# A change to a kernel

A Trainium2 kernel in raw Bass. Each change is traced through the code before it is run; then its result is given, and at the end why.

## The inputs

From the reference program:

~~~python
kernel_name = 'mk_xattn_ffn_d1_seqx_r4_72a2ea'
~~~

The reference program's inputs, by name, type and shape:

~~~text
x: float32 [32, 128, 256]
ctx_1024: float32 [32, 128, 256]
L0_xattn_igate_kernel: float32 [768, 4]
L0_xattn_igate_bias: float32 [4]
L0_xattn_fgate_kernel: float32 [768, 4]
L0_xattn_fgate_bias: float32 [4]
L0_xattn_outnorm_scale: float32 [256]
L0_ffn_router_w: float32 [8, 256]
L0_ffn_w1: float32 [8, 256, 1024]
L0_ffn_w2: float32 [8, 1024, 256]
~~~

## The kernel

This version passes the check below. Parts that the changes do not touch are left out, as marked.

~~~python
from contextlib import ExitStack
import numpy as np
import concourse.bass as bass
from concourse import mybir
ALU = mybir.AluOpType
ACT = mybir.ActivationFunctionType
AX = mybir.AxisListType
F32, F16, BF16, I32 = mybir.dt.float32, mybir.dt.float16, mybir.dt.bfloat16, mybir.dt.int32
P = 128
NB, S, D = 32, 128, 256
NH, DH = 4, 64
NE, HID = 8, 1024
G = 4
NG = NB // G
NT = NB * S
CK = D // P
MK = HID // P
R = G * NH
FG = 32
PARTS = 3
KP = 32 * (PARTS - 1) + 32
ROW = D + 4
REGION = NT + P
RING = 3
TILES = -(-(2 * NT // P + NE - 1) // RING) * RING
SPARE = NE * REGION
PIECES = 2
WSCALE = 16.0
W1, W2 = CK * HID, MK * D
EPS = 1e-5
NEG = -1e30
C_IDENT = 0
C_W8 = C_IDENT + P
C_EBASE = C_W8 + NE
C_THR = C_EBASE + NE
C_TILE = C_THR + NB
C_TOK = C_TILE + TILES
# ... lines 38 to 42 left out
B_HMASK = B_HSEL + G * NH * P
B_TRI = B_HMASK + NH
B_ONES = B_TRI + P
C_BF = B_ONES + P
def after(eng, sem, value):
    if isinstance(value, int) and value <= 0:
        return
    eng.wait_ge(sem, value)
def apart(eng, sem):
    eng.sem_inc(sem, 1)
def build(nc, x, ctx_in, ig_k, ig_b, fg_k, fg_b, gamma, router_w, w1, w2, cf, cb, pad_rows, out):
    with ExitStack() as stack:
# ... lines 55 to 58 left out
        def sem(name):
            return stack.enter_context(nc.semaphore(name))
        rows = nc.dram_tensor("rows", (SPARE + P, ROW), F32, kind="Internal").ap()
        wsplit = nc.dram_tensor("wsplit", (NE, P, 2 * (W1 + W2)), F16, kind="Internal").ap()
        cst = sb("cst", [P, C_F32])
        cbf = sb("cbf", [P, C_BF], BF16)
        ident = cst[:, C_IDENT:C_IDENT + P]
        ident_h = sb("ident_h", [P, P], F16)
        tri_h = sb("tri_h", [P, P], F16)
        ones_h = sb("ones_h", [P, P], F16)
        pad = sb("pad", [P, ROW])
        gate_w = sb("gate_w", [P, 3 * CK, 2, NH])
        gate_wb = sb("gate_wb", [P, 2 * CK, G, FG + R])
        gate_b = sb("gate_b", [FG + R, 1])
# ... lines 73 to 76 left out
        xt = [sb(f"xt{p}", [P, G, D]) for p in range(2)]
        vt = [sb(f"vt{p}", [P, G, NH, DH + 1]) for p in range(2)]
        xn = sb("xn", [P, G, D])
        st1 = sb("st1", [P, G, 6])
        mv1 = sb("mv1", [P, G, 2])
# ... lines 82 to 109 left out
        x1 = [sb(f"x1_{p}", [P, G, D]) for p in range(2)]
# ... lines 111 to 114 left out
        xn2 = sb("xn2", [P, G, D])
# ... lines 116 to 143 left out
        tok = sb("tok", [P, G])
        wcv = [sb(f"wcv{p}", [P, 2 * (W1 + W2)], F16) for p in range(2)]
        wring = sb("wring", [P, RING, 2 * (W1 + W2)], F16)
        wst = [wring[:, p, :].bitcast(F32) for p in range(2)]
        te3 = xn2[:, :, :].rearrange("p r d -> p (r d)")[:, 0:NE * NB].rearrange("p (e j) -> p e j", e=NE)
        te = sb("te", [P, NE])
        ncnt = sb("ncnt", [P, NE])
# ... lines 151 to 158 left out
        chg = sb("chg", [P, TILES])
        tab = sb("tab", [P, 3, TILES], I32)
        padr = sb("padr", [P, NE], I32)
        xrow = [sb(f"xrow{i}", [P, ROW]) for i in range(RING)]
        free = dt_[0][:, :, :].rearrange("p a n -> p (a n)")
        xT = [free[:, D * i:D * (i + 1)].bitcast(F16).rearrange("p (j n) -> p j n", j=2 * CK) for i in range(RING)]
# ... lines 165 to 169 left out
        yc = free[:, D * RING:D * (RING + 1)]
        yo = [ct[1][:, :, :].rearrange("p a n -> p (a n)")[:, D * i:D * (i + 1)] for i in range(RING)]
# ... lines 172 to 174 left out
        TB, KB, DB = [T0, T1], [KE, KO], [DE, DO]
        VB = [UB, KE, KO, UB]
# ... lines 177 to 182 stand in the diff
        s_rwt = sem("router_transposed")
        s_rwc = sem("router_copied")
        s_x = [sem(f"x_loaded{p}") for p in range(2)]
        s_c = [sem(f"ctx_loaded{p}") for p in range(2)]
        s_xc = [sem(f"x_copied{p}") for p in range(2)]
        s_vc = sem("values_centred")
        s_wst = [sem(f"weights_loaded{p}") for p in range(2)]
        s_bn1 = sem("x_stats")
        s_mv1 = sem("x_mean_var")
        s_ve1 = sem("x_var_eps")
        s_rs1 = sem("x_rstd")
        s_xn = sem("x_normed")
# ... lines 195 to 224 left out
        s_tg = sem("head_gamma")
        s_x1 = sem("x1_ready")
# ... lines 227 to 242 left out
        s_cu = sem("count_steps")
# ... lines 244 to 248 left out
        s_meta = sem("row_meta")
        s_sc = [sem(f"rows_scattered{p}") for p in range(2)]
        s_w16 = sem("second_weights_scaled")
        s_wh1 = sem("first_weights_high")
# ... lines 253 to 261 stand in the diff
        s_wr1 = [sem(f"tile_first_weights{i}") for i in range(RING)]
        s_wr2 = [sem(f"tile_second_weights{i}") for i in range(RING)]
# ... lines 264 to 271 left out
        s_cw = sem("row_weight")
        s_yc = sem("out_cross_copied")
# ... lines 274 to 280 stand in the diff
                return (g, g % 2, g // 2) if 0 <= g < NG else None
            for t in range(-2, 2):
                step(*(group(t + i) for i in (2, 1, 0, -1, -2)))
            with eng.Fori(1, NG // 2 - 1) as q:
                even = [(2 * q + 2 * i, 0, q + i) for i in (1, 0, -1)]
                odd = [(2 * q + 2 * i + 1, 1, q + i) for i in (1, 0, -1)]
                step(even[0], odd[1], even[1], odd[2], even[2])
                step(odd[0], even[0], odd[1], even[1], odd[2])
            for t in range(NG - 2, NG + 2):
                step(*(group(t + i) for i in (2, 1, 0, -1, -2)))
        def tiles(eng, tile):
            for i in range(RING):
                tile(i, i, 0)
            with eng.Fori(1, TILES // RING - 1) as it:
                for i in range(RING):
                    tile(RING * it + i, i, it)
# ... lines 297 to 300 left out
        def _(sp):
            gk_i = ig_k.rearrange("(c p) h -> p c h", p=P)
            gk_f = fg_k.rearrange("(c p) h -> p c h", p=P)
            sp.dma_start(xt[0][:, :, :], x[0:G].rearrange("b p d -> p b d")).then_inc(s_x[0], 16)
            sp.dma_start(cst[:, :], cf).then_inc(s_cst, 16)
            sp.dma_start(gate_w[:, :, 0, :], gk_i).then_inc(s_cst, 16)
            sp.dma_start(gate_w[:, :, 1, :], gk_f).then_inc(s_cst, 16)
# ... lines 308 to 314 stand in the diff
                after(sp, s_xc[p], 16 * q)
                if isinstance(g, int) and g == 0:
                    return
                sp.dma_start(xt[p][:, :, :], x[bass.ds(g * G, G)].rearrange("b p d -> p b d")).then_inc(s_x[p], 16)
            def load_c(g, p, q):
                after(sp, s_tq, G * (g - 1))
                after(sp, s_vc, g - 1)
                sp.dma_start(ctn[p][:, :, :], ctx_in[bass.ds(g * G, G)].rearrange("b p d -> p b d")
                             ).then_inc(s_c[p], 16)
            def load_w(g, p, q):
                after(sp, s_wl1, g - 1)
                after(sp, s_wl2, g - 1)
                sp.dma_start(wst[p][:, 0:W1].rearrange("p (c n) -> p c n", c=CK),
                             w1[bass.ds(g, 1)].rearrange("o (c p) n -> p (o c) n", p=P)).then_inc(s_wst[p], 16)
                sp.dma_start(wst[p][:, W1:W1 + W2].rearrange("p (m n) -> p m n", m=MK),
                             w2[bass.ds(g, 1)].rearrange("o (m p) n -> p (o m) n", p=P)).then_inc(s_wst[p], 16)
            def copy_x(g, p, q):
                sp.wait_ge(s_x[p], 16 * (q + 1))
                apart(sp, s_apart["sp"])
                after(sp, s_xn2, G * (g - 1))
                apart(sp, s_apart["sp"])
# ... lines 336 to 347 stand in the diff
                    copy_x(*t)
                if k:
# ... lines 350 to 352 left out
                    load_w(*t)
                if l:
# ... lines 355 to 374 stand in the diff
                for half, s_free, s_loaded in ((0, s_h, s_wr1), (1, s_m2, s_wr2)):
                    after(sp, s_free, 2 * (i - RING + 1))
                    for part in range(PIECES):
# ... lines 378 to 383 stand in the diff
        def _(pe):
            pe.wait_ge(s_cst, N_CST)
            for c in range(CK):
# ... lines 387 to 395 stand in the diff
                if b < 2:
                    after(pe, s_rTc, 2 * (g - 3) + b + 1)
                if b == 0:
                    pe.wait_ge(s_c[p], 16 * (q + 1))
                for j in range(CK):
                    pe.transpose(TB[b % 2][:, j * P:(j + 1) * P], xn[:, b, j * P:(j + 1) * P], ident)
                for j in range(CK):
                    mm = pe.transpose(TB[b % 2][:, (CK + j) * P:(CK + j + 1) * P],
                                      ctn[p][:, b, j * P:(j + 1) * P], ident)
# ... lines 405 to 414 left out
            def neg_logd_turn(g, p, q):
                pe.wait_ge(s_gnm, g + 1)
                after(pe, s_qk, G * (min(g + 2, NG) if isinstance(g, int) else g + 2))
                apart(pe, s_apart["pe"])
                pe.transpose(T0[:, 0:R], gnm[:, :], ident[0:R, 0:R]).then_inc(s_nT, 1)
# ... lines 420 to 463 left out
            def router_turn(g, p, q, h):
# ... lines 465 to 470 left out
                for b2 in range(2):
                    for j in range(CK):
                        mm = pe.transpose(TB[h][:, (2 * b2 + j) * P:(2 * b2 + j + 1) * P],
                                          xn2[:, 2 * h + b2, j * P:(j + 1) * P], ident)
                mm.then_inc(s_rt, 1)
            def logits(g, p, q):
                after(pe, s_dt, 4 * (min(g + 2, NG) if isinstance(g, int) else g + 2) - 1)
# ... lines 478 to 483 left out
            def ranks(g, p, q):
                pe.wait_ge(s_msk, g + 1)
                after(pe, s_qk, G * (min(g + 4, NG) if isinstance(g, int) else g + 4))
                after(pe, s_cu, 2 * g)
                pe.matmul(RK, tri_h[:, :], msk[:, :, :], start=True, stop=False, skip_group_check=True)
                for n in range(1, G):
                    pe.matmul(RK[:, n * NE:], ones_h[:, :], msk[:, 0:G - n, :], start=False,
                              stop=False, skip_group_check=True)
                for b in range(G):
                    mm = pe.matmul(RK[:, b * NE:(b + 1) * NE], ones_h[:, :], cum[:, :], start=False,
                                   stop=(b == G - 1), skip_group_check=True)
                mm.then_inc(s_rank, 1)
            def step(k, n, t, m, l):
                if n:
                    turn(*n, 0)
                    turn(*n, 1)
                    gates(*n, 0)
# ... lines 501 to 506 stand in the diff
                    for h in range(2):
# ... lines 508 to 523 left out
                    logits(*m)
                if t:
# ... lines 526 to 532 stand in the diff
            def turn(i, k, it):
                pe.wait_ge(s_xr[k], 16 * (it + 1))
                after(pe, s_xtc, i)
                xr = xrow[k][:, :].bitcast(F16)
                for j in range(2 * CK):
                    mm = pe.transpose(xp[:, j * P:(j + 1) * P], xr[:, j * P:(j + 1) * P], ident_h[:, :])
                mm.then_inc(s_xtp, 1)
            def hidden(i, k, it, a):
                if a == 0:
                    pe.wait_ge(s_wr1[k], 16 * PIECES * (it + 1))
# ... lines 543 to 545 left out
                for m4 in range(4):
                    m = 4 * a + m4
                    o = HPS[a][:, m4 * P:(m4 + 1) * P]
                    for c in range(CK):
                        hi = wring[:, k, c * HID + m * P:c * HID + (m + 1) * P]
                        lo = wring[:, k, W1 + c * HID + m * P:W1 + c * HID + (m + 1) * P]
# ... lines 552 to 555 left out
            def output(i, k, it, a):
                if a == 0:
                    pe.wait_ge(s_wr2[k], 16 * PIECES * (it + 1))
# ... lines 559 to 562 left out
                for m4 in range(4):
                    w = 2 * W1 + (4 * a + m4) * 2 * D
                    pe.matmul(YP[k][:, 0:2 * D], gh[a][:, m4, :], wring[:, k, w:w + 2 * D],
                              start=(a == 0 and m4 == 0), stop=False, skip_group_check=True)
                    mm = pe.matmul(YP[k][:, D:2 * D], gl[a][:, m4, :], wring[:, k, w:w + D],
                                   start=False, stop=(a == 1 and m4 == 3), skip_group_check=True)
                mm.then_inc(s_m2, 1)
            def tile(i, k, it):
                hidden(i, k, it, 0)
                if not (isinstance(i, int) and i == 0):
                    output(i - 1, (k - 1) % RING, it, 1)
                hidden(i, k, it, 1)
                if not (isinstance(i, int) and i == TILES - 1):
                    turn(i + 1, (k + 1) % RING, it + (k + 1) // RING)
                output(i, k, it, 0)
            pe.wait_ge(s_slot, 2 * NG)
# ... lines 579 to 582 left out
        def _(act):
# ... lines 584 to 587 left out
                act.activation(qkT[p][:, b, :, :], TB[b % 2][:, :].rearrange("p (j n) -> p j n", j=2 * CK),
                               ACT.Copy).then_inc(s_qk, 1)
# ... lines 590 to 595 stand in the diff
                act.wait_ge(s_ge, g + 1)
                act.activation(gl_[:, :], ge[:, :], ACT.Ln, bias=1.0).then_inc(s_gl, 1)
# ... lines 598 to 606 left out
            def values(g, p, q, b):
# ... lines 608 to 612 left out
                hd = VB[b][:, 0:NH * (DH + 1)].rearrange("p (h d) -> p h d", h=NH)
                act.activation(u[:, NH * b:NH * (b + 1), :], hd, ACT.Copy).then_inc(s_u, 1)
                act.activation(sq[:, NH * b:NH * (b + 1), :], hd[:, :, 0:DH], ACT.Square).then_inc(s_sq, 1)
            def split_w1(g, p, q):
                after(act, s_wo[p], 16 * q)
                act.activation(wcv[p][:, 0:W1], wst[p][:, 0:W1], ACT.Copy, scale=WSCALE).then_inc(s_wh1, 1)
            def scale_w2(g, p, q):
                act.wait_ge(s_wst[p], 32 * (q + 1))
                act.activation(wst[p][:, W1:W1 + W2], wst[p][:, W1:W1 + W2], ACT.Copy, scale=WSCALE).then_inc(s_w16, 1)
            def split_w2(g, p, q):
                act.wait_ge(s_w16, g + 1)
                act.activation(wcv[p][:, 2 * W1:].rearrange("p (m k n) -> p m k n", m=MK, k=2)[:, :, 0, :],
                               wst[p][:, W1:W1 + W2].rearrange("p (m n) -> p m n", m=MK), ACT.Copy
                               ).then_inc(s_wh2, 1)
            def row_high(g, p, q):
                act.wait_ge(s_xn2, G * (g + 1))
                act.wait_ge(s_sc[p], 16 * (2 * G * q + 1))
                act.activation(rowb[p][:, :, 0:D // 2].bitcast(F16), xn2[:, :, :], ACT.Copy).then_inc(s_hi, 1)
# ... lines 631 to 637 left out
            def router_exp(g, p, q):
                act.wait_ge(s_rk, 10 * g + 8)
                after(act, s_meta, g)
                act.activation(e21[:, :], d21[:, :], ACT.Exp).then_inc(s_e21, 1)
            def step(k, n, t, m, l):
# ... lines 643 to 651 left out
                if t:
# ... lines 653 to 656 left out
                    split_w2(*t)
# ... lines 658 to 665 left out
                    log_sigmoid(*n)
                if t:
# ... lines 668 to 678 stand in the diff
                after(act, s_glo, 2 * i + a - 1)
                act.activation(gf[a], HPS[a][:, :], ACT.Gelu, scale=1.0 / WSCALE).then_inc(s_gf, 1)
# ... lines 681 to 683 left out
            def cross(i, k):
# ... lines 685 to 687 left out
                act.activation(yc, YP[k][:, D:2 * D], ACT.Copy, scale=cw[k][:, :]).then_inc(s_yc, 1)
            def tile(i, k, it):
                gelu(i, 0)
                if not (isinstance(i, int) and i == 0):
                    cross(i - 1, (k - 1) % RING)
                gelu(i, 1)
            act.wait_ge(s_ct, 4 * NG)
            tiles(act, tile)
# ... lines 696 to 701 stand in the diff
            dve.memset(gate_wb[:, :, :, :], 0.0).then_inc(s_prep, 1)
            dve.wait_ge(s_cst, N_CST)
            dve.tensor_tensor(gate_w[:, CK:2 * CK, :, :], gate_w[:, CK:2 * CK, :, :],
                              gate_w[:, 2 * CK:3 * CK, :, :], ALU.add).then_inc(s_prep, 1)
            dve.wait_ge(s_prep, N_PREP - 1)
            for b in range(G):
                for i in range(2):
                    cp = dve.tensor_copy(gate_wb[:, :, b, FG * i + NH * b:FG * i + NH * (b + 1)],
                                         gate_w[:, 0:2 * CK, i, :])
            cp.then_inc(s_prep, 1)
            dve.wait_ge(s_rwt, 1)
            dve.tensor_copy(rwT[:, :, :], SF[:, 0:CK * NE].rearrange("p (c e) -> p c e", c=CK)).then_inc(s_rwc, 1)
            dve.wait_ge(s_prep, N_PREP)
# ... lines 715 to 731 stand in the diff
                for b in range(G):
                    dve.tensor_scalar(xn[:, b, :], xt[p][:, b, :], mv1[:, b, 0:1], rs1[:, b:b + 1],
                                      ALU.subtract, ALU.mult).then_inc(s_xn, 1)
            def ctx_means(g, p, q):
                dve.wait_ge(s_c[p], 16 * (q + 1))
                after(dve, s_vm, g)
                dve.reduce_sum(vsum[:, :], ctn[p][:, :, :].rearrange("p b (h d) -> p (b h) d", h=NH), AX.X
# ... lines 739 to 742 left out
            def scores(g, p, q, h):
                dve.wait_ge(s_kq, 2 * g + h + 1)
                after(dve, s_pv, G * (g - 1) + 2 * h + 2)
                for par in range(2):
                    dve.wait_ge(s_dt, 2 * (2 * g + h) + par + 1)
# ... lines 748 to 754 stand in the diff
                after(dve, s_xn2, G * g)
                after(dve, s_ve2, g)
                for b in range(G):
                    dve.wait_ge(s_bn2, G * g + b + 1)
                    apart(dve, s_apart["dve"])
                    dve.bn_aggr(mv2[:, b, :], st2[:, b, :]).then_inc(s_mv2, 1)
            def x1_norm(g, p, q):
                dve.wait_ge(s_rs2, g + 1)
                for b in range(G):
                    dve.tensor_scalar(xn2[:, b, :], x1[p][:, b, :], mv2[:, b, 0:1], rs2[:, b:b + 1],
                                      ALU.subtract, ALU.mult).then_inc(s_xn2, 1)
            def split_w1(g, p, q):
                dve.wait_ge(s_wh1, g + 1)
                dve.scalar_tensor_tensor(wcv[p][:, W1:2 * W1], wst[p][:, 0:W1], WSCALE, wcv[p][:, 0:W1],
                                         ALU.mult, ALU.subtract).then_inc(s_wl1, 1)
            def parts_top_two_and_head_var(n, t, m):
                if n:
                    gn, pn, _ = n
                    after(dve, s_d, 4 * (gn - 1))
# ... lines 774 to 779 left out
                if n:
                    dve.wait_ge(s_pt, PARTS * gn + 1)
                    dve.tensor_tensor(gr[:, :, :], gm[:, :, :], parts[pn][0:R, :, :], ALU.subtract).then_inc(s_gr, 1)
# ... lines 783 to 785 left out
                if n:
                    dve.wait_ge(s_gr, 3 * gn + 1)
# ... lines 788 to 796 left out
                if n:
                    dve.wait_ge(s_gr, 3 * gn + 2)
                    dve.tensor_tensor(gr2[:, :, :], gr[:, :, :], grb[:, :, :], ALU.subtract).then_inc(s_gr, 1)
# ... lines 800 to 808 left out
                if n:
                    dve.wait_ge(s_gr, 3 * gn + 3)
# ... lines 811 to 818 left out
                if m:
                    dve.wait_ge(s_km, 4 * g + 2)
                    dve.scalar_tensor_tensor(lg2[:, :, :], oh1[:, :, :], -3e38, lg[:, :, :], ALU.mult, ALU.add
                                             ).then_inc(s_rk, 1)
                if t:
                    dve.wait_ge(s_n, 5 * gt + 2)
                    dve.tensor_scalar(n1[:, :], n2[:, :], 1e-6, None, ALU.add).then_inc(s_n, 1)
# ... lines 826 to 833 left out
                if t:
                    dve.wait_ge(s_ss, gt + 1)
                    dve.wait_ge(s_n, 5 * gt + 4)
                    after(dve, s_hrs, gt)
# ... lines 838 to 843 stand in the diff
                                      ALU.mult).then_inc(s_mb, 1)
                if m:
# ... lines 846 to 848 left out
                    dve.tensor_tensor(d21[:, :], m2[:, :], m1[:, :], ALU.subtract).then_inc(s_rk, 1)
# ... lines 850 to 856 left out
                    dve.tensor_tensor(key[:, :, :], oh1[:, :, :], oh2[:, :, :], ALU.add).then_inc(s_rk, 1)
                    dve.wait_ge(s_rk, 10 * g + 9)
                    dve.tensor_copy(msk[:, :, :], key[:, :, :]).then_inc(s_msk, 1)
# ... lines 860 to 865 stand in the diff
                                  ).then_inc(s_gi, 1)
            def slots(g, p, q):
                dve.wait_ge(s_rank, g + 1)
                dve.wait_ge(s_rk, 10 * g + 10)
                dve.tensor_tensor(rb[:, :, :], RK.rearrange("p (b e) -> p b e", b=G),
                                  cst[:, C_EBASE:C_EBASE + NE].unsqueeze(1).to_broadcast([P, G, NE]),
                                  ALU.add).then_inc(s_sl, 1)
                dve.tensor_tensor(cum[:, :], cum[:, :], csum[:, :], ALU.add).then_inc(s_cu, 2)
                dve.wait_ge(s_e21, g + 1)
                dve.tensor_scalar(den[:, :], e21[:, :], 1.0, None, ALU.add).then_inc(s_mt, 1)
                dve.wait_ge(s_sl, 3 * g + 1)
                dve.tensor_tensor(a1[:, :, :], oh1[:, :, :], rb[:, :, :], ALU.mult).then_inc(s_sl, 1)
                dve.tensor_tensor(a2[:, :, :], oh2[:, :, :], rb[:, :, :], ALU.mult).then_inc(s_sl, 1)
                dve.wait_ge(s_mt, 5 * g + 1)
                dve.reciprocal(c1[:, :], den[:, :]).then_inc(s_mt, 1)
                dve.wait_ge(s_sc[p], 16 * (2 * G * q + 1))
                dve.wait_ge(s_sl, 3 * g + 3)
                for k, a in enumerate((a1, a2)):
                    dve.reduce_sum(sf[:, k, :], a[:, :, :], AX.X).then_inc(s_sf, 1)
                dve.wait_ge(s_mt, 5 * g + 2)
                dve.tensor_tensor(c2[:, :], e21[:, :], c1[:, :], ALU.mult).then_inc(s_mt, 1)
                dve.wait_ge(s_sf, 2 * g + 2)
                dve.tensor_copy(slot[p][:, :, :], sf[:, :, :]).then_inc(s_slot, 2)
                dve.wait_ge(s_mt, 5 * g + 3)
                dve.tensor_tensor(den[:, :], c1[:, :], c2[:, :], ALU.subtract).then_inc(s_mt, 1)
                dve.tensor_scalar(rowb[p][:, :, D + 2], c2[:, :], 1.0 / WSCALE, None, ALU.mult)
                dve.tensor_scalar(rowb[p][:, :, D + 3], km1[:, :], -1.0, float(NE), ALU.mult, ALU.add)
                dve.tensor_copy(rowb[p][:, :, D].bitcast(I32), tok[:, :]).then_inc(s_mt, 1)
                dve.wait_ge(s_mt, 5 * g + 5)
                dve.tensor_scalar(tok[:, :], tok[:, :], float(G * P), None, ALU.add)
                dve.tensor_scalar(rowb[p][:, :, D + 1], den[:, :], 1.0 / WSCALE, None, ALU.mult
                                  ).then_inc(s_meta, 1)
            def scans(g, p, q):
                dve.wait_ge(s_gl, g + 1)
                dve.wait_ge(s_gmn, g + 1)
                dve.tensor_tensor_scan(gcs[:, :], gmn[:, :], gl_[:, :], 0.0, ALU.add, ALU.subtract).then_inc(s_gcs, 1)
                dve.wait_ge(s_gcs, g + 1)
                dve.wait_ge(s_gi, g + 1)
                dve.tensor_tensor(gm[:, 0, :], gi[:, :], gcs[:, :], ALU.add).then_inc(s_ng, 1)
# ... lines 905 to 908 left out
                dve.tensor_tensor(gnm[:, :], gm[:, 1, :], gcs[:, :], ALU.subtract).then_inc(s_gnm, 1)
            def head_norm(g, p, q):
# ... lines 911 to 914 left out
                dve.tensor_tensor(hn, u[:, :, 0:DH], hrs[:, :].unsqueeze(2).to_broadcast([P, R, DH]),
                                  ALU.mult).then_inc(s_tt, 1)
# ... lines 917 to 927 stand in the diff
                    scores(*t, 0)
                if m:
                    x1_stats(*m)
                if t:
# ... lines 932 to 938 stand in the diff
                if k:
                    x_norm(*k)
                if n:
# ... lines 942 to 952 stand in the diff
                step[0] += 1
                ins.then_inc(s_tb, 1)
                dve.wait_ge(s_tb, step[0])
            i_b = cst[:, C_TILE:C_TILE + TILES]
# ... lines 957 to 962 stand in the diff
            link(dve.tensor_tensor_scan(ctl[:, :], te[:, :], te[:, :], 0.0, ALU.add, ALU.bypass))
            link(dve.tensor_scalar(wt[:, :], te[:, :], -1.0, float(REGION // P), ALU.mult, ALU.add))
            link(dve.tensor_tensor(le[:, :, :], i_b.unsqueeze(2).to_broadcast([P, TILES, NE]),
                                   ctl[:, :].unsqueeze(1).to_broadcast([P, TILES, NE]), ALU.is_ge))
            link(dve.reduce_sum(idr[:, :], le[:, :, :], AX.X))
            link(dve.tensor_scalar(etab[:, :], idr[:, :], float(NE - 1), None, ALU.min))
            link(dve.tensor_tensor(lw[:, :, :], le[:, :, :], wt[:, :].unsqueeze(1).to_broadcast([P, TILES, NE]),
                                   ALU.mult))
            link(dve.reduce_sum(adr[:, :], lw[:, :, :], AX.X))
            link(dve.tensor_tensor(ad2[:, :], adr[:, :], i_b, ALU.add))
            link(dve.tensor_scalar(adr[:, :], ad2[:, :], float(SPARE // P), float(P), ALU.min, ALU.mult))
            link(dve.memset(chg[:, 0:RING], 1.0))
# ... lines 975 to 982 stand in the diff
                dve.wait_ge(s_xtp, i + 1)
# ... lines 984 to 988 left out
                dve.tensor_scalar(cw0[:, :], xrow[k][:, D + 3:D + 4], etab[:, bass.ds(i, 1)],
                                  xrow[k][:, D + 1:D + 2], ALU.is_equal, ALU.mult).then_inc(s_cw0, 1)
                dve.wait_ge(s_cw0, i + 1)
                after(dve, s_sa, 16 * (i - RING + 1))
                dve.tensor_copy(dst[k][:, :], xrow[k][:, D:D + 1].bitcast(I32))
                dve.tensor_tensor(cw[k][:, :], cw0[:, :], xrow[k][:, D + 2:D + 3], ALU.add).then_inc(s_cw, 1)
            def low(i, a):
# ... lines 996 to 998 left out
                dve.tensor_tensor(gl[a][:, :, :], gf[a].rearrange("p (m n) -> p m n", m=4),
                                  gh[a][:, :, :], ALU.subtract).then_inc(s_glo, 1)
            def sum_up(i, k):
                dve.wait_ge(s_yc, i + 1)
                after(dve, s_sa, 16 * (i - RING + 1))
                dve.scalar_tensor_tensor(yo[k], YP[k][:, 0:D], cw[k][:, 0:1], yc, ALU.mult, ALU.add
                                         ).then_inc(s_yo, 1)
            def tile(i, k, it):
                low(i, 0)
                if not (isinstance(i, int) and i == 0):
                    sum_up(i - 1, (k - 1) % RING)
                if not (isinstance(i, int) and i == TILES - 1):
                    copies(i + 1, (k + 1) % RING, it + (k + 1) // RING)
                low(i, 1)
# ... lines 1013 to 1016 left out
        def _(pool):
# ... lines 1018 to 1027 stand in the diff
                apart(pool, s_apart["pool"])
                pool.tensor_scalar(ve1[:, :], mv1[:, :, 1], EPS, None, ALU.add).then_inc(s_ve1, 1)
# ... lines 1030 to 1035 stand in the diff
                after(pool, s_pv, G * (g - 1))
                pool.tensor_tensor(vt[p][:, :, :, 0:DH].rearrange("p b h d -> p (b h) d"),
                                   ctn[p][:, :, :].rearrange("p b (h d) -> p (b h) d", h=NH),
                                   vmean[:, :].unsqueeze(2).to_broadcast([P, R, DH]),
                                   ALU.subtract).then_inc(s_vc, 1)
# ... lines 1041 to 1044 left out
            def residual(g, p, q):
                pool.wait_ge(s_tg, g + 1)
                pool.wait_ge(s_xc[p], 16 * (q + 1))
                pool.tensor_tensor(x1[p][:, :, :], x1[p][:, :, :], xn2[:, :, :], ALU.add).then_inc(s_x1, 1)
            def x1_rstd(g, p, q):
                pool.wait_ge(s_mv2, G * (g + 1))
                after(pool, s_rs2, g)
                apart(pool, s_apart["pool"])
                pool.tensor_scalar(ve2[:, :], mv2[:, :, 1], EPS, None, ALU.add).then_inc(s_ve2, 1)
# ... lines 1054 to 1056 left out
            def split_w2(g, p, q):
                pool.wait_ge(s_wh2, g + 1)
                v = wcv[p][:, 2 * W1:].rearrange("p (m k n) -> p m k n", m=MK, k=2)
                pool.tensor_tensor(v[:, :, 1, :], wst[p][:, W1:W1 + W2].rearrange("p (m n) -> p m n", m=MK),
                                   v[:, :, 0, :], ALU.subtract).then_inc(s_wl2, 1)
            def row_low(g, p, q):
                pool.wait_ge(s_hi, g + 1)
                pool.tensor_tensor(rowb[p][:, :, D // 2:D].bitcast(F16), xn2[:, :, :],
                                   rowb[p][:, :, 0:D // 2].bitcast(F16), ALU.subtract).then_inc(s_lo, 1)
            def scatter(g, p, q, half):
                if half == 0:
                    pool.wait_ge(s_lo, g + 1)
                    pool.wait_ge(s_meta, g + 1)
                    pool.wait_ge(s_slot, 2 * (g + 1))
                    apart(pool, s_apart["pool"])
                for b in (0, 1) if half == 0 else (2, 3):
                    for k in range(2):
                        pool.indirect_dma_start(
# ... lines 1075 to 1091 stand in the diff
                if t:
                    head_rstd(*t)
            groups(pool, step)
            for p in range(2):
                pool.wait_ge(s_x1o[p], 16 * NG // 2)
            pool.wait_ge(s_sc[1], 16 * (2 * G * NG // 2 + 1))
            def tile(i, k, it):
                pool.wait_ge(s_yo, i + 1)
                pool.wait_ge(s_cw, i + 1)
                after(pool, s_sa, 16 * i)
                apart(pool, s_apart["pool"])
                pool.indirect_dma_start(
                    out=out[:, :], out_offset=bass.IndirectOffsetOnAxis(ap=dst[k][:, 0:1], axis=0),
                    in_=yo[k], in_offset=None, compute_op=ALU.add).then_inc(s_sa, 16)
            tiles(pool, tile)
            pool.wait_ge(s_sa, 16 * TILES)
def constants():
# ... lines 1109 to 1112 left out
    cf[:, C_EBASE:C_EBASE + NE] = REGION * np.arange(NE)
    cf[:, C_THR:C_THR + NB] = P * np.arange(NB)
    cf[:, C_TILE:C_TILE + TILES] = np.arange(TILES)
    cf[:, C_TOK:C_TOK + G] = P * np.arange(G)[None] + part[:, None]
    cb = np.zeros((P, C_BF), np.float32)
    cb[:, B_IDENT:B_IDENT + P] = np.eye(P)
    mask = np.where(part[None] < part[:, None], NEG, 0.0)
    cb[:, B_MASK:B_MASK + 2 * P] = np.concatenate([mask, mask], 1)
# ... lines 1121 to 1130 left out
    pad = np.zeros((P, ROW), np.float32)
# ... lines 1132 to 1149 left out
~~~

## The check

Each version is built for the chip and then run in the instruction-level simulator with its race detector on. The run must end, and the outputs must be finite and agree with the reference within bounds. A version can fail by a data race, a semaphore race, a deadlock, NaN or inf, wrong values, a read of memory that it has not written, or a refusal by the build. The simulator fills memory that was never written with NaN and refuses most reads of bytes that still belong to an earlier tile.

## Change 1, to the kernel above

~~~diff
--- before.py
+++ after.py
@@ -177,6 +177,7 @@
         LG = DE[:, 0:G * NE]
         RK = T1[:, 0:G * NE]
         s_cst = sem("constants_loaded")
+        s_gb = sem("gate_biases_loaded")
         s_cbf = sem("selectors_loaded")
         s_prep = sem("prepared_by_vector")
         s_prepg = sem("prepared_by_pool")
@@ -253,9 +254,12 @@
         s_wh2 = sem("second_weights_high")
         s_wl1 = sem("first_weights_low")
         s_wl2 = sem("second_weights_low")
+        s_wl2v = sem("last_second_weights_low")
+        s_x1v = sem("last_x1_ready")
         s_wo = [sem(f"weights_stored{p}") for p in range(2)]
         s_cnt = sem("counts_ready")
         s_tb = sem("table_steps")
+        s_pr = sem("pad_rows_known")
         s_tab = sem("table_ready")
         s_pad = sem("pads_stored")
         s_xr = [sem(f"tile_loaded{i}") for i in range(RING)]
@@ -274,7 +278,7 @@
         s_yo = sem("out_ready")
         s_sa = sem("out_added")
         s_apart = {n: sem(f"waits_apart_{n}") for n in ("sp", "pe", "dve", "pool")}
-        N_CST = 16 * (6 + 2 * G)
+        N_CST = 16 * 6
         N_PREP = 6
         def groups(eng, step):
             def group(g):
@@ -308,7 +312,6 @@
             sp.dma_start(gam[:, :], gamma.rearrange("(o d) -> o d", o=1).to_broadcast([P, D])).then_inc(s_cst, 16)
             sp.dma_start(rw[:, :], router_w).then_inc(s_cst, 16)
             sp.dma_start(pad[:, :], pad_rows).then_inc(s_cst, 16)
-            sp.dma_start(cbf[:, :], cb.bitcast(BF16)).then_inc(s_cbf, 16)
             def load_x(g, p, q):
                 after(sp, s_xn, G * (g - 1))
                 apart(sp, s_apart["sp"])
@@ -336,12 +339,18 @@
                 after(sp, s_x1o[p], 16 * q)
                 sp.dma_start(x1[p][:, :, :], xt[p][:, :, :]).then_inc(s_xc[p], 16)
             def store_x1(g, p, q):
-                sp.wait_ge(s_x1, g + 1)
+                if isinstance(g, int) and g == NG - 1:
+                    sp.wait_ge(s_x1v, 1)
+                else:
+                    sp.wait_ge(s_x1, g + 1)
                 sp.dma_start(out[bass.ds(g * G * P, G * P), :].rearrange("(b p) d -> p b d", p=P),
                              x1[p][:, :, :]).then_inc(s_x1o[p], 16)
             def store_w(g, p, q):
                 sp.wait_ge(s_wl1, g + 1)
-                sp.wait_ge(s_wl2, g + 1)
+                if isinstance(g, int) and g == NG - 1:
+                    sp.wait_ge(s_wl2v, 1)
+                else:
+                    sp.wait_ge(s_wl2, g + 1)
                 sp.dma_start(wsplit[bass.ds(g, 1)].rearrange("o p n -> (o p) n"), wcv[p][:, :]).then_inc(s_wo[p], 16)
             def step(k, n, t, m, l):
                 if t:
@@ -355,20 +364,15 @@
                     store_w(*l)
                 if m:
                     store_x1(*m)
+                if k and isinstance(k[0], int) and k[0] == 1:
+                    sp.dma_start(cbf[:, :], cb.bitcast(BF16)).then_inc(s_cbf, 16)
             groups(sp, step)
-            sp.wait_ge(s_tab, 1)
-            for p in range(2):
-                sp.wait_ge(s_sc[p], 16 * (2 * G * NG // 2 + 1))
-                sp.wait_ge(s_wo[p], 16 * NG // 2)
-            for e in range(NE):
-                r = sp.value_load(padr[0:1, e:e + 1], min_val=e * REGION, max_val=e * REGION + NT)
-                sp.dma_start(rows[bass.ds(r, P), :], pad[:, :]).then_inc(s_pad, 16)
-            sp.wait_ge(s_pad, 16 * NE)
-            def tile(i, k, it):
+            def load_rows(i, k, it):
                 after(sp, s_xtp, i - RING + 1)
                 after(sp, s_cw, i - RING + 1)
                 r = sp.value_load(tab[0:1, 1, bass.ds(i, 1)], min_val=0, max_val=SPARE)
                 sp.dma_start(xrow[k][:, :], rows[bass.ds(r, P), :]).then_inc(s_xr[k], 16)
+            def load_weights(i, k, it):
                 e = sp.value_load(tab[0:1, 0, bass.ds(i, 1)], min_val=0, max_val=NE - 1)
                 need = sp.value_load(tab[0:1, 2, bass.ds(i, 1)], min_val=0, max_val=1)
                 w_e = wsplit[bass.ds(e, 1)].rearrange("o p n -> (o p) n")
@@ -378,6 +382,17 @@
                         n = 2 * W1 // PIECES
                         at = slice((half * PIECES + part) * n, (half * PIECES + part + 1) * n)
                         sp.dma_start(wring[:, k, at], w_e[:, at], cond=need).then_inc(s_loaded[k], 16)
+            def tile(i, k, it):
+                load_rows(i, k, it)
+                if not (isinstance(i, int) and i == 0):
+                    load_weights(i, k, it)
+            sp.wait_ge(s_tab, 1)
+            for p in range(2):
+                sp.wait_ge(s_wo[p], 16 * NG // 2)
+            load_weights(0, 0, 0)
+            for p in range(2):
+                sp.wait_ge(s_sc[p], 16 * (2 * G * NG // 2 + 1))
+            sp.wait_ge(s_pad, 16 * NE)
             tiles(sp, tile)
             sp.wait_ge(s_sa, 16 * TILES)
         @block.tensor
@@ -387,9 +402,7 @@
                 mm = pe.transpose(SF[:, c * NE:(c + 1) * NE], rw[:, c * P:(c + 1) * P], ident[0:NE, 0:NE])
             mm.then_inc(s_rwt, 1)
             pe.wait_ge(s_rwc, 1)
-            pe.wait_ge(s_cbf, 16)
-            pe.wait_ge(s_prep, N_PREP + 1)
-            pe.wait_ge(s_prepg, 3)
+            pe.wait_ge(s_prep, N_PREP)
             def turn(g, p, q, b):
                 pe.wait_ge(s_xn, G * g + b + 1)
                 after(pe, s_qk, G * g + b - 1)
@@ -501,6 +514,10 @@
                     turn(*n, 2)
                     gates(*n, 1)
                     turn(*n, 3)
+                if t and isinstance(t[0], int) and t[0] == 0:
+                    pe.wait_ge(s_cbf, 16)
+                    pe.wait_ge(s_prep, N_PREP + 1)
+                    pe.wait_ge(s_prepg, 3)
                 if t:
                     neg_logd_turn(*t)
                 if t:
@@ -526,7 +543,7 @@
                     values(*t, 2)
                     values(*t, 3)
             groups(pe, step)
-            pe.wait_ge(s_meta, NG)
+            pe.wait_ge(s_cu, 2 * NG)
             pe.matmul(T0[:, 0:NE], ones_h[:, :], cum[:, :], start=True, stop=True).then_inc(s_cnt, 1)
             XP, YP, HPS = SF, [KE, KO, UB], [DE, DO]
             xp = XP[:, 0:CK * P].bitcast(F16)
@@ -590,6 +607,8 @@
             def log_sigmoid(g, p, q):
                 act.wait_ge(s_gt, G * (g + 1))
                 after(act, s_gcs, g)
+                if isinstance(g, int) and g == 0:
+                    act.wait_ge(s_gb, 16 * 2 * G)
                 act.activation(ga[:, :], SF[FG:FG + R, 0:P], ACT.Abs, bias=gate_b[FG:FG + R, :]).then_inc(s_ga, 1)
                 act.wait_ge(s_ga, g + 1)
                 act.activation(ge[:, :], ga[:, :], ACT.Exp, scale=-1.0).then_inc(s_ge, 1)
@@ -668,11 +687,15 @@
                     values(*t, 2)
                     values(*t, 3)
             for b in range(G):
-                act.dma_start(gate_b[NH * b:NH * b + NH, :], ig_b.rearrange("(h o) -> h o", o=1)).then_inc(s_cst, 16)
+                act.dma_start(gate_b[NH * b:NH * b + NH, :], ig_b.rearrange("(h o) -> h o", o=1)).then_inc(s_gb, 16)
                 act.dma_start(gate_b[FG + NH * b:FG + NH * b + NH, :], fg_b.rearrange("(h o) -> h o", o=1)
-                              ).then_inc(s_cst, 16)
+                              ).then_inc(s_gb, 16)
+            groups(act, step)
+            act.wait_ge(s_pr, 1)
             act.wait_ge(s_cst, N_CST)
-            groups(act, step)
+            for e in range(NE):
+                r = act.value_load(padr[0:1, e:e + 1], min_val=e * REGION, max_val=e * REGION + NT)
+                act.dma_start(rows[bass.ds(r, P), :], pad[:, :]).then_inc(s_pad, 16)
             HPS, YP = [DE, DO], [KE, KO, UB]
             def gelu(i, a):
                 act.wait_ge(s_h, 2 * i + a + 1)
@@ -696,6 +719,18 @@
             cross(TILES - 1, RING - 1)
         @block.vector
         def _(dve):
+            def x_stats(g, p, q):
+                dve.wait_ge(s_x[p], 16 * (q + 1))
+                for b in range(G):
+                    after(dve, s_mv1, G * (g - 1) + b + 1)
+                    dve.bn_stats(st1[:, b, :], xt[p][:, b, :]).then_inc(s_bn1, 1)
+                after(dve, s_xn, G * g)
+                after(dve, s_ve1, g)
+                for b in range(G):
+                    dve.wait_ge(s_bn1, G * g + b + 1)
+                    apart(dve, s_apart["dve"])
+                    dve.bn_aggr(mv1[:, b, :], st1[:, b, :]).then_inc(s_mv1, 1)
+            x_stats(0, 0, 0)
             for p in range(2):
                 dve.memset(parts[p][:, :, :], 0.0).then_inc(s_prep, 1)
             dve.memset(cum[:, :], 0.0).then_inc(s_prep, 1)
@@ -715,17 +750,6 @@
             w8 = cst[:, C_W8:C_W8 + NE].unsqueeze(1).to_broadcast([P, G, NE])
             def spread(t):
                 return t[:, :].unsqueeze(2).to_broadcast([P, G, NE])
-            def x_stats(g, p, q):
-                dve.wait_ge(s_x[p], 16 * (q + 1))
-                for b in range(G):
-                    after(dve, s_mv1, G * (g - 1) + b + 1)
-                    dve.bn_stats(st1[:, b, :], xt[p][:, b, :]).then_inc(s_bn1, 1)
-                after(dve, s_xn, G * g)
-                after(dve, s_ve1, g)
-                for b in range(G):
-                    dve.wait_ge(s_bn1, G * g + b + 1)
-                    apart(dve, s_apart["dve"])
-                    dve.bn_aggr(mv1[:, b, :], st1[:, b, :]).then_inc(s_mv1, 1)
             def x_norm(g, p, q):
                 dve.wait_ge(s_rs1, g + 1)
                 after(dve, s_tq, G * g)
@@ -748,7 +772,10 @@
                     dve.scalar_tensor_tensor(ct[h][:, par, :], KB[par][:, :], DH ** -0.5, dt_[h][:, par, :],
                                              ALU.mult, ALU.mult).then_inc(s_ct, 1)
             def x1_stats(g, p, q):
-                dve.wait_ge(s_x1, g + 1)
+                if isinstance(g, int) and g == NG - 1:
+                    dve.wait_ge(s_x1v, 1)
+                else:
+                    dve.wait_ge(s_x1, g + 1)
                 for b in range(G):
                     after(dve, s_mv2, G * (g - 1) + b + 1)
                     dve.bn_stats(st2[:, b, :], x1[p][:, b, :]).then_inc(s_bn2, 1)
@@ -838,6 +865,8 @@
                     dve.scalar_tensor_tensor(hv[:, :], ss[:, :], 1.0 / DH, n2[:, :], ALU.mult, ALU.add
                                              ).then_inc(s_n, 1)
                 if n:
+                    if isinstance(gn, int) and gn == 0:
+                        dve.wait_ge(s_cbf, 16)
                     dve.wait_ge(s_pt, PARTS * (gn + 1))
                     dve.tensor_tensor(mblk[pn][:, :, :], parts[pn][:, 1:2, :].to_broadcast([KP, NH, P]),
                                       cbf[0:KP, B_HMASK:B_HMASK + NH].unsqueeze(2).to_broadcast([KP, NH, P]),
@@ -860,6 +889,8 @@
                     dve.reduce_sum(csum[:, :], key[:, :, :].rearrange("p b e -> p e b"), AX.X).then_inc(s_rk, 1)
             def gates_biased(g, p, q):
                 dve.wait_ge(s_ga, g + 1)
+                if isinstance(g, int) and g == 0:
+                    dve.wait_ge(s_gb, 16 * 2 * G)
                 dve.tensor_scalar(gmn[:, :], SF[FG:FG + R, 0:P], gate_b[FG:FG + R, :], 0.0, ALU.add, ALU.min
                                   ).then_inc(s_gmn, 1)
                 dve.tensor_scalar(gi[:, :], SF[0:R, 0:P], gate_b[0:R, :], -1.0, ALU.add, ALU.mult
@@ -917,11 +948,26 @@
                 dve.wait_ge(s_tt, g + 1)
                 dve.tensor_tensor(xn2[:, :, :], xn2[:, :, :], gam[:, :].unsqueeze(1).to_broadcast([P, G, D]),
                                   ALU.mult).then_inc(s_tg, 1)
+            def split_w2(g, p, q):
+                dve.wait_ge(s_wh2, g + 1)
+                v = wcv[p][:, 2 * W1:].rearrange("p (m k n) -> p m k n", m=MK, k=2)
+                dve.tensor_tensor(v[:, :, 1, :], wst[p][:, W1:W1 + W2].rearrange("p (m n) -> p m n", m=MK),
+                                  v[:, :, 0, :], ALU.subtract).then_inc(s_wl2v, 1)
+            def residual(g, p, q):
+                dve.wait_ge(s_tg, g + 1)
+                dve.wait_ge(s_xc[p], 16 * (q + 1))
+                dve.tensor_tensor(x1[p][:, :, :], x1[p][:, :, :], xn2[:, :, :], ALU.add).then_inc(s_x1v, 1)
             def step(k, n, t, m, l):
-                if k:
+                if k and not (isinstance(k[0], int) and k[0] == 0):
                     x_stats(*k)
+                if l and not t:
+                    slots(*l)
+                if m and not t:
+                    split_w2(*m)
                 if m:
                     head_norm(*m)
+                if m and not t:
+                    residual(*m)
                 if n:
                     ctx_means(*n)
                 if t:
@@ -932,7 +978,7 @@
                     scores(*t, 1)
                 if m:
                     x1_norm(*m)
-                if l:
+                if l and t:
                     slots(*l)
                 if t:
                     split_w1(*t)
@@ -942,11 +988,11 @@
                     gates_biased(*n)
                     scans(*n)
                 parts_top_two_and_head_var(n, t, m)
-            dve.tensor_copy(ident_h[:, :], ident)
-            dve.wait_ge(s_cbf, 16)
-            dve.tensor_copy(tri_h[:, :], cbf[:, B_TRI:B_TRI + P])
-            dve.tensor_copy(tok[:, :], cst[:, C_TOK:C_TOK + G])
-            dve.tensor_copy(ones_h[:, :], cbf[:, B_ONES:B_ONES + P]).then_inc(s_prep, 1)
+                if n and isinstance(n[0], int) and n[0] == 0:
+                    dve.tensor_copy(ident_h[:, :], ident)
+                    dve.tensor_copy(tok[:, :], cst[:, C_TOK:C_TOK + G])
+                    dve.tensor_copy(tri_h[:, :], cbf[:, B_TRI:B_TRI + P])
+                    dve.tensor_copy(ones_h[:, :], cbf[:, B_ONES:B_ONES + P]).then_inc(s_prep, 1)
             groups(dve, step)
             step = [0]
             def link(ins):
@@ -957,6 +1003,7 @@
             dve.wait_ge(s_cnt, 1)
             dve.wait_ge(s_lo, NG)
             link(dve.tensor_copy(ncnt[:, :], T0[:, 0:NE]))
+            dve.tensor_tensor(padr[:, :], ncnt[:, :], cst[:, C_EBASE:C_EBASE + NE], ALU.add).then_inc(s_pr, 1)
             link(dve.tensor_tensor(te3[:, :, :], ncnt[:, :].unsqueeze(2).to_broadcast([P, NE, NB]),
                                    cst[:, C_THR:C_THR + NB].unsqueeze(1).to_broadcast([P, NE, NB]), ALU.is_gt))
             link(dve.reduce_sum(te[:, :], te3[:, :, :], AX.X))
@@ -975,8 +1022,7 @@
             link(dve.tensor_tensor(chg[:, RING:TILES], etab[:, RING:TILES], etab[:, 0:TILES - RING], ALU.not_equal))
             link(dve.tensor_copy(tab[:, 0, :], etab[:, :]))
             link(dve.tensor_copy(tab[:, 1, :], adr[:, :]))
-            link(dve.tensor_copy(tab[:, 2, :], chg[:, :]))
-            dve.tensor_tensor(padr[:, :], ncnt[:, :], cst[:, C_EBASE:C_EBASE + NE], ALU.add).then_inc(s_tab, 1)
+            dve.tensor_copy(tab[:, 2, :], chg[:, :]).then_inc(s_tab, 1)
             YP = [KE, KO, UB]
             xp = SF[:, 0:CK * P].bitcast(F16)
             def copies(i, k, it):
@@ -1018,10 +1064,6 @@
             for p in range(2):
                 pool.memset(vt[p][:, :, :, DH:DH + 1], 1.0).then_inc(s_prepg, 1)
             pool.memset(mhalf[:, :], -0.5).then_inc(s_prepg, 1)
-            pool.wait_ge(s_prepg, 3)
-            pool.wait_ge(s_cst, N_CST)
-            pool.dma_start(rows[SPARE:SPARE + P, :], pad[:, :]).then_inc(s_sc[0], 16)
-            pool.dma_start(out[NT:NT + P, :], pad[:, 0:D]).then_inc(s_sc[1], 16)
             def x_rstd(g, p, q):
                 pool.wait_ge(s_mv1, G * (g + 1))
                 after(pool, s_rs1, g)
@@ -1030,6 +1072,11 @@
                 pool.wait_ge(s_ve1, g + 1)
                 after(pool, s_xn, G * g)
                 pool.tensor_tensor(rs1[:, :], ve1[:, :], mhalf[:, 0:G], ALU.pow).then_inc(s_rs1, 1)
+            pool.wait_ge(s_prepg, 3)
+            x_rstd(0, 0, 0)
+            pool.wait_ge(s_cst, N_CST)
+            pool.dma_start(rows[SPARE:SPARE + P, :], pad[:, :]).then_inc(s_sc[0], 16)
+            pool.dma_start(out[NT:NT + P, :], pad[:, 0:D]).then_inc(s_sc[1], 16)
             def centre(g, p, q):
                 pool.wait_ge(s_vm, g + 1)
                 pool.wait_ge(s_c[p], 16 * (q + 1))
@@ -1075,17 +1122,21 @@
                             out=rows[:, :], out_offset=bass.IndirectOffsetOnAxis(ap=slot[p][:, k, b:b + 1], axis=0),
                             in_=rowb[p][:, b, :], in_offset=None).then_inc(s_sc[p], 16)
             def step(k, n, t, m, l):
-                if k:
+                if k and not (isinstance(k[0], int) and k[0] == 0):
                     x_rstd(*k)
-                if m:
+                if m and t:
                     residual(*m)
                 if n:
                     centre(*n)
+                if l and m and not t:
+                    scatter(*l, 0)
                 if m:
                     x1_rstd(*m)
+                if m and t:
                     split_w2(*m)
                 if l:
-                    scatter(*l, 0)
+                    if t or not m:
+                        scatter(*l, 0)
                     scatter(*l, 1)
                 if m:
                     row_low(*m)
~~~

### Trace

1. Hunks in order.
   - New semaphores are `s_gb`, `s_wl2v`, `s_x1v` and `s_pr`.
   - `N_CST` drops from 16*14 to 16*6.
   - SP: the `cbf` load moves into the step with k=1. The last-group waits in `store_x1` and `store_w` use the new names. The pad stores leave SP, and `tile` splits into `load_rows` and `load_weights`.
   - PE: the waits for `s_cbf`, the seventh `s_prep` and `s_prepg` move to t=0. The count matmul into T0 waits on `s_cu`.
   - ACT: gate biases count on `s_gb`. The pad stores arrive after `groups`.
   - DVE: `x_stats(0)` comes first. Group 7 takes `split_w2` and `residual`. `slots` moves earlier in the tail. `padr` is computed earlier.
   - Pool: `x_rstd(0)` moves earlier. Group 7 work is dropped. `scatter(6, 0)` comes earlier.

2. Trips. NG is 8. The prologue t=-2..1 gives (k,n,t,m,l) = (0,-,-,-,-), (1,0,-,-,-), (2,1,0,-,-), (3,2,1,0,-). The middle trip t=2 is (4,3,2,1,0). The tail is (-,7,6,5,4), (-,-,7,6,5), (-,-,-,7,6), (-,-,-,-,7). So `m and not t` holds only for m=7 and `l and not t` for l=6 and 7, all Python ints. Each `isinstance(g, int) and g == NG - 1` test therefore meets its group.

3. Does `N_CST` match? SP increments `s_cst` for cst, two gate_w halves, gam, rw and pad: six. ACT's eight `gate_b` loads now give `s_gb` 128, and both printed readers wait `16 * 2 * G` = 128 at g=0. Counts agree.

4. ACT's own `s_cst` wait moved behind `groups`. The printed ACT group code reads PSUM, weights, `xn2`, `gate_b` and the computed tiles `ga`, `ge` and `d21`, none of it loaded on `s_cst` except the biases now counted on `s_gb`. ACT waits `s_cst` again before reading `pad`.

5. Does anything read `cbf` before it lands? SP issues it in its t=-1 step, where `load_x(1)` has no positive wait except on counts already zero. DVE reads B_HMASK in `parts_top_two_and_head_var` for n=0 after `dve.wait_ge(s_cbf, 16)`. The tri_h and ones_h copies follow it. PE before the moved waits runs only the transposes of `rw` and `turn` and `gates` of n, with `ident` and `gate_wb`. Some DVE lines in that function are left out.

6. `s_prep`: two parts memsets, cum, gate_wb, gate_w add make 5, so `N_PREP - 1` matches. The last gate_wb copy makes 6, which PE awaits before `gates`. ones_h makes 7, awaited at t=0, before ranks at t=2. The `vt` ones come from Pool on `s_prepg`, awaited in the same place. No circular wait: DVE's t=-1 step needs SP's t=-1 and PE's n=0 work only.

7. Early statistics. `x_stats(0)` waits `s_x[0]` 16, the first DMA issued. Its `after` values are at most 0. Pool waits `s_prepg` 3, which covers mhalf, then runs `x_rstd(0)`. Both steps skip k=0, so `s_mv1` and `s_rs1` still count each group once.

8. Group 7 on DVE. `split_w2(7)` waits `s_wh2` 8; ACT's `split_w2(*t)` runs at t=7. That increment is itself behind `s_w16`, so `wst[1]` is scaled. `residual(7)` waits `s_tg` 8 and `s_xc[1]` 64. `copy_x(7)` runs at t=7, needing `s_x1o[1]` 48, which group 5's store at t=6 supplies. `x1_stats(7)` waits `s_x1v`, so `x1_norm` cannot overwrite xn2 before `residual` has read it. `store_x1(7)` and `store_w(7)` wait the new semaphores. `load_w` asks `s_wl2` at most 6, and Pool still supplies 7. Operands are SBUF at partition 0, legal on DVE.

9. Could early `slots(6)` deadlock at t=8? It needs `s_rank` 7, `s_rk` 70, `s_e21` 7 and `s_sc[0]` 400. `s_rk` comes from DVE at t=7; `s_sc[0]` from the scatters of groups 0, 2 and 4, the last at t=6, plus the first store. `router_turn(7, ...)` on PE reads xn2 of a later `x1_norm(7)`, so ranks(6) must precede it. `ranks` writes T1, as does `router_turn(h=1)`, and its printed waits are `s_msk`, `s_qk` and `s_cu`, none for the router copy. Its `s_qk` count G*(g+4) is exactly that step's turns. After `logits` only values are issued. This points to ranks before the router turns. The call sites of `ranks` and `router_exp` are left out, so this remains an inference.

10. Pool at t=8: `scatter(6, 0)` needs `s_lo` 7 (t=7), and `s_meta` 7 and `s_slot` 14 from DVE's `slots(6)`, which come before anything needing `x1_rstd(7)`. At t=9, m is None, so `if t or not m` issues half 0 once. At t=8 it is skipped there, and half 1 follows. Each half is issued once per group.

11. Count matmul: the final cum add brings `s_cu` to 16, so cum is finished. T0's last earlier users are the router copies, which precede logits(7), ranks(7) and hence `slots(7)`. T1, not T0, holds RK. Beyond `cum` and T0, the dropped `s_meta` wait guarded nothing printed that PE touches before `pe.wait_ge(s_slot, 2 * NG)`.

12. `padr` follows a linked ncnt copy and reads cst. ACT waits `s_pr` before its `value_load`. `tab` rows 0 and 1 are linked, so complete before row 2's copy raises `s_tab`.

13. Do pad stores race with scatters, now that the `s_sc` wait before them is gone? Pads write rows e*REGION+ncnt for 128 rows. Scatters write e*REGION+rank with rank below ncnt: were a rank equal to ncnt, the earlier pad store would have erased that token's row in the passing version. The last pad row ends at REGION since ncnt is at most NT. The bytes are disjoint, and SPARE lies beyond. Row loads wait both `s_sc` values and `s_pad` 128. The Trainium skill's DMA page gives no order between these pad stores and the scatters, which are on different queues, but their disjoint bytes need none.

14. `load_weights(0)` precedes the scatters' wait but follows `s_wo` 64 on both parities. All wsplit stores have landed, and each store waited for the last readers of wst, which aliases wring. `tile(0)` does not reload. Later tiles load normally, so `s_wr1` and `s_wr2` counts are unchanged.

15. Weighing. No printed line gives a failure. The riskiest new access is the ACT pad store into `rows` alongside scatters, closed by row disjointness and `sp.wait_ge(s_pad, 16 * NE)` before loads. The remaining doubt is the unseen placement of `router_exp` and `ranks` at t=8. The forecast is a pass.

Verdict before the run: it passes the check (chance of passing: 77 in 100).

### Result

The version passed the check.

## Why change 1 passed

A near version failed with a semaphore race:

~~~text
SemaphoreRace: DVE (I-5003) increments semaphore 183:second_weights_low from 7 to 8 and is not ordered after SP (I-240)'s wait for it >= 7, which can be met by Pool (I-5676) (incremented it to 7) and also by this update: on hardware the wait may pass after either.
~~~

From that version to this one:

~~~diff
--- before.py
+++ after.py
@@ -255,4 +255,6 @@
         s_wl1 = sem("first_weights_low")
         s_wl2 = sem("second_weights_low")
+        s_wl2v = sem("last_second_weights_low")
+        s_x1v = sem("last_x1_ready")
         s_wo = [sem(f"weights_stored{p}") for p in range(2)]
         s_cnt = sem("counts_ready")
@@ -338,10 +340,16 @@
                 sp.dma_start(x1[p][:, :, :], xt[p][:, :, :]).then_inc(s_xc[p], 16)
             def store_x1(g, p, q):
-                sp.wait_ge(s_x1, g + 1)
+                if isinstance(g, int) and g == NG - 1:
+                    sp.wait_ge(s_x1v, 1)
+                else:
+                    sp.wait_ge(s_x1, g + 1)
                 sp.dma_start(out[bass.ds(g * G * P, G * P), :].rearrange("(b p) d -> p b d", p=P),
                              x1[p][:, :, :]).then_inc(s_x1o[p], 16)
             def store_w(g, p, q):
                 sp.wait_ge(s_wl1, g + 1)
-                sp.wait_ge(s_wl2, g + 1)
+                if isinstance(g, int) and g == NG - 1:
+                    sp.wait_ge(s_wl2v, 1)
+                else:
+                    sp.wait_ge(s_wl2, g + 1)
                 sp.dma_start(wsplit[bass.ds(g, 1)].rearrange("o p n -> (o p) n"), wcv[p][:, :]).then_inc(s_wo[p], 16)
             def step(k, n, t, m, l):
@@ -765,5 +773,8 @@
                                              ALU.mult, ALU.mult).then_inc(s_ct, 1)
             def x1_stats(g, p, q):
-                dve.wait_ge(s_x1, g + 1)
+                if isinstance(g, int) and g == NG - 1:
+                    dve.wait_ge(s_x1v, 1)
+                else:
+                    dve.wait_ge(s_x1, g + 1)
                 for b in range(G):
                     after(dve, s_mv2, G * (g - 1) + b + 1)
@@ -942,9 +953,9 @@
                 v = wcv[p][:, 2 * W1:].rearrange("p (m k n) -> p m k n", m=MK, k=2)
                 dve.tensor_tensor(v[:, :, 1, :], wst[p][:, W1:W1 + W2].rearrange("p (m n) -> p m n", m=MK),
-                                  v[:, :, 0, :], ALU.subtract).then_inc(s_wl2, 1)
+                                  v[:, :, 0, :], ALU.subtract).then_inc(s_wl2v, 1)
             def residual(g, p, q):
                 dve.wait_ge(s_tg, g + 1)
                 dve.wait_ge(s_xc[p], 16 * (q + 1))
-                dve.tensor_tensor(x1[p][:, :, :], x1[p][:, :, :], xn2[:, :, :], ALU.add).then_inc(s_x1, 1)
+                dve.tensor_tensor(x1[p][:, :, :], x1[p][:, :, :], xn2[:, :, :], ALU.add).then_inc(s_x1v, 1)
             def step(k, n, t, m, l):
                 if k and not (isinstance(k[0], int) and k[0] == 0):
~~~

The change moves group 7's `split_w2` and `residual` from Pool to DVE while Pool keeps groups 0 to 6, so one count would have two engines raising it. The near version let DVE raise `s_wl2`. SP's wait for 7 there is the one in `store_w(6)`, which means that Pool has finished `split_w2(6)`. The message says that Pool raised it to 7, that DVE raises it from 7 to 8, and that SP's wait can be met by either. In the printed lines DVE's `split_w2(7)` waits for `s_wh2`, which ACT raises, and nothing printed holds it until SP has passed that wait or until Pool has made the seventh increment. If DVE came first, the seventh increment would be DVE's, and SP could store `wcv[0]` with the low part of group 6 unfinished (not run).

This version ends DVE's instruction in `.then_inc(s_wl2v, 1)` and lets `store_w(7)` use `sp.wait_ge(s_wl2v, 1)`. `s_wl2` keeps Pool as its only printed writer and stops at 7; `load_w` asks for at most 6. `s_x1v` separates the count of `residual` in the same way, but the message does not name that pair, and the printed code orders it: DVE's `x1_stats(6)` waits for `s_x1` to reach 7 before DVE reaches `residual(7)`, so an eighth increment of `s_x1` by DVE would come after Pool's seventh. The deciding rule, that an increment which a `wait_ge` did not count, and which could meet it in place of one that it counted, must be ordered after the wait or after the increments that the wait counted, is the one behind the message. In the kernel before the change Pool alone raised `s_wl2`, in program order.

On a chip. No chip run of this version is shown, and a pass in the simulator leaves that open.

The trace in hindsight. The forecast was right. Step 8 decided it: it matched the waits of group 7 to the new semaphores and found that `load_w` asks for at most 6 and Pool supplies 7. It never asked which increments could meet `store_w(6)`, and step 15 put the main risk on the pad stores.

Step 9 is false in "exactly that step's turns": for `ranks(6)` the count is 4*min(10, 8) = 32, reached by group 7's turns at t=6, and t=8 has no turns. That step's placing of `ranks` and `router_exp` rested on left-out lines. The pass settles its deadlock doubt and the doubt over `cbf` readers in step 5, as far as the simulator goes. Step 6 is false in "only": DVE's t=-1 step also waits for Pool's `s_rs1` of group 1 in `x_norm` and for ACT's `s_ga` and `s_gl` of group 0 in `gates_biased` and `scans`. Its conclusion that no wait is circular still agrees with the pass.

To carry over. When the last trip of a loop's work moves to another engine, list every wait on the semaphore that work raises, earlier trips' waits included, and check that the new engine's increment cannot meet one before the old engine's does.
